# A change to a kernel

A Trainium2 kernel in raw Bass. Each change is traced through the code before it is run; then its result is given, and at the end why.

## The inputs

From the reference program:

~~~python
kernel_name = 'mk_early_fusion_d2_tok_img768_r4_2f24eb'
~~~

The reference program's inputs, by name, type and shape:

~~~text
x: float32 [32, 64, 64, 3]
txt: float32 [32, 128, 192]
L0_tok_W: float32 [768, 192]
L0_tok_b: float32 [192]
L0_tok_pos_emb: float32 [16, 192]
L0_attn_Wq: float32 [192, 768]
L0_attn_Wk: float32 [192, 768]
L0_attn_Wv: float32 [192, 768]
L0_attn_pool_W: float32 [3, 64, 64]
L0_attn_pool_b: float32 [3, 64]
L0_attn_pool_g: float32 [3, 64]
L0_attn_pool_be: float32 [3, 64]
L0_attn_exp_W: float32 [3, 64, 64]
L0_attn_exp_b: float32 [3, 64]
L0_attn_exp_g: float32 [3, 64]
L0_attn_exp_be: float32 [3, 64]
L0_attn_Wo: float32 [768, 192]
L0_attn_bo: float32 [192]
L0_ffn_norm_scale: float32 [192]
L0_ffn_gate_w: float32 [16, 192]
L0_ffn_gate_b: float32 [16]
L0_ffn_mlp1_w: float32 [16, 768, 192]
L0_ffn_mlp1_b: float32 [16, 768]
L0_ffn_mlp2_w: float32 [16, 192, 384]
L0_ffn_mlp2_b: float32 [16, 192]
L1_attn_Wqkv: float32 [576, 192]
L1_attn_Wproj: float32 [192, 192]
L1_attn_bproj: float32 [192]
L1_attn_s_q: float32 []
L1_attn_s_k: float32 []
L1_attn_s_v: float32 []
L1_attn_s_attn: float32 []
L1_attn_s_after: float32 []
L1_ffn_v_w: float32 [192]
L1_ffn_v_b: float32 []
L1_ffn_gate_w: float32 [192, 8]
L1_ffn_gate_b: float32 [8]
L1_ffn_w1: float32 [8, 192, 768]
L1_ffn_b1: float32 [8, 768]
L1_ffn_w2: float32 [8, 768, 192]
L1_ffn_b2: float32 [8, 192]
L1_ffn_out_w: float32 [2, 192]
L1_ffn_out_b: float32 [192]
L1_ffn_bk_scale: float32 [192]
~~~

## The kernel

This version passes the check below. Parts that the changes do not touch are left out, as marked.

~~~python
from contextlib import ExitStack
import numpy as np
import concourse.bass as bass
from concourse import mybir
from concourse.alu_op_type import AluOpType as ALU
F32 = mybir.dt.float32
BF16 = mybir.dt.bfloat16
I32 = mybir.dt.int32
U32 = mybir.dt.uint32
ACT = mybir.ActivationFunctionType
AX = mybir.AxisListType.X
P = 128
B, N, NIMG = 32, 144, 16
D = 192
DC = D // 2
TOK = B * N
NT = TOK // P
LN_EPS = 1e-5
NH, HD = 12, 64
# ... lines 20 to 23 left out
NPOOL = N // POOL
TPOOL = B * NPOOL
NPT = -(-TPOOL // P)
E0, K0, I0 = 16, 4, 384
E1, K1, I1 = 8, 2, 768
SLOT0 = (TOK * K0 + E0 * (P - 1)) // P
# ... lines 30 to 35 stand in the diff
def later(i, ring):
    return not isinstance(i, int) or i >= ring
def pipelined(eng, count, unroll, *stages):
    lag = max(s[0] for s in stages)
    first = unroll * (-(-(lag + 2 * unroll) // unroll))
    if count <= first or (count - first) < 2 * unroll:
        first = count
    last = first + (count - first) // unroll * unroll
# ... lines 44 to 55 left out
class Model:
    def __init__(self, nc, ins, out, ctx):
        self.nc, self.ins, self.out, self.ctx = nc, ins, out, ctx
        self.finished = []
        self.var_raw, self.var_raws = ctx.enter_context(nc.semaphore('var_raw')), 0
        self.passed = ctx.enter_context(nc.semaphore('passed'))
    def sb(self, ctx, name, shape, dt=F32):
        return ctx.enter_context(self.nc.sbuf_tensor(name, shape, dt))
    def psum(self, ctx, name, shape, dt=F32):
        return ctx.enter_context(self.nc.psum_tensor(name, shape, dt))
    def sem(self, ctx, name):
# ... lines 67 to 73 left out
    def sems(self, ctx, prefix, names):
        return [self.sem(ctx, f"{prefix}_{n}") for n in names.split()]
def embed(m, ctx, h, posb):
    nc, ins = m.nc, m.ins
# ... lines 78 to 83 left out
        loaded, posb_ready, emb_mm, emb_done, h0_text, h0_img, h_in = m.sems(
            c, "em", "loaded posb_ready emb_mm emb_done h0_text h0_img h_in")
# ... lines 86 to 102 left out
            def _(act):
                act.dma_start(m.h0.rearrange("(b n) d -> b n d", n=N)[:, NIMG:, :], ins["txt"]).then_inc(h0_text, 16)
            @block.tensor
            def _(pe):
                pe.wait_ge(loaded, 64)
                for g in range(4):
                    for k in range(6):
                        mm = pe.matmul(ps[:, g, 0:D], patches[:, k, g * P:(g + 1) * P], tok_w[:, k, :],
                                       start=(k == 0), stop=(k == 5))
                    mm.then_inc(emb_mm, 1)
            @block.vector
            def _(dve):
                dve.wait_ge(loaded, 64)
                dve.tensor_tensor(posb[:], posb[:], tok_b[:], ALU.add).then_inc(posb_ready, 1)
                dve.wait_ge(posb_ready, 1)
                for g in range(4):
                    dve.wait_ge(emb_mm, g + 1)
                    dve.tensor_tensor(emb[:, g, :], ps[:, g, 0:D], posb[:], ALU.add).then_inc(emb_done, 1)
def constants(m, ctx):
    nc, ins = m.nc, m.ins
# ... lines 123 to 130 left out
    with ExitStack() as c:
        mean = m.sb(c, "w_mean", [P, 12])
# ... lines 133 to 137 left out
        loaded, done, step = m.sems(c, "ct", "loaded done step")
        with nc.Block() as block:
            @block.sync
            def _(sp):
                for t, name in ((m.ident, "ident"), (m.mlp_w, "mlp_w"), (m.mlp_g, "mlp_g"),
                                (m.mlp_be, "mlp_be"), (braw, "mlp_b")):
                    sp.dma_start(t[:], ins[name]).then_inc(loaded, 16)
            @block.gpsimd
            def _(pool):
                pool.memset(m.half[:], -0.5).then_inc(done, 1)
                pool.memset(m.ones3[:], 1.0).then_inc(done, 1)
                pool.memset(m.eps[:], LN_EPS).then_inc(done, 1)
# ... lines 150 to 175 left out
def layernorm_T(m, h, xT, tag, xpT=None):
    nc = m.nc
    with ExitStack() as c:
        stats = m.sb(c, tag + "stats", [P, NT, 6])
        mean = m.sb(c, tag + "mean", [P, NT])
        var = m.sb(c, tag + "var", [P, NT])
        tmp = m.sb(c, tag + "tmp", [P, NT])
        rstd = m.sb(c, tag + "rstd", [P, NT])
        xn = m.sb(c, tag + "xn", [P, 2, D])
        tp = m.psum(c, tag + "tp", [P, 2, 512])
        stat, step, var_ok, std_ok, xn_ok, tp_ok, xT_ok, xp_ok = m.sems(
            c, tag, "stat step var_ok std_ok xn_ok tp_ok xT_ok xp_ok")
        with nc.Block() as block:
# ... lines 189 to 209 left out
            def _(pe):
                def turn(i, s):
                    pe.wait_ge(xn_ok, i + 1)
                    if later(i, 2):
                        pe.wait_ge(xT_ok, i - 1)
                    for k in range(2):
                        mm = pe.transpose(tp[0:DC, s, k * P:(k + 1) * P], xn[:, s, k * DC:(k + 1) * DC], m.ident[:])
                    mm.then_inc(tp_ok, 1)
                pipelined(pe, NT, 2, (0, turn))
            @block.scalar
            def _(act):
                act.wait_ge(step, MOMENTS)
                act.activation(tmp[:], var[:], ACT.Sqrt, bias=m.eps[:, 0:1]).then_inc(std_ok, 1)
                def copy(i, s):
                    act.wait_ge(tp_ok, i + 1)
                    act.sem_inc(m.passed, 1)
                    act.activation(xT[:, :, bass.ds(i * P, P)],
                                   tp[0:DC, s, 0:2 * P].rearrange("p (c n) -> p c n", c=2), ACT.Copy).then_inc(xT_ok, 1)
                pipelined(act, NT, 2, (0, copy))
MOMENTS = 6
def moments(m, dve, stats, mean, var, tmp, step):
# ... lines 231 to 236 left out
    link(dve.tensor_tensor(mean[:], even, odd, ALU.add))
    link(dve.tensor_tensor(tmp[:], even, odd, ALU.subtract))
    link(dve.tensor_scalar(mean[:], mean[:], 0.5, None, ALU.mult))
# ... lines 240 to 243 left out
    dve.wait_ge(m.var_raw, m.var_raws)
    link(dve.tensor_scalar(var[:], var[:], 1.0 / D, None, ALU.mult))
def keys(m, xT, wk, kpT):
    with ExitStack() as c:
        ex = m.sb(c, "k_exp", [P, 2, HP, N])
# ... lines 249 to 266 stand in the diff
                def project(b, s):
                    if later(b, 2):
                        pe.wait_ge(k_ok, b - 1)
                    pe_project(pe, ps, s, wk, xT, b).then_inc(mm_ok, 1)
                pipelined(pe, B, 2, (0, project))
            @block.scalar
            def _(act):
                def exp(b, s):
                    act.wait_ge(mm_ok, b + 1)
                    if later(b, 2):
                        act.wait_ge(k_ok, b - 1)
                    act.activation(ex[:, s].rearrange("p (g h) n -> p g (h n)", g=2), proj(s), ACT.Exp).then_inc(exp_ok, 1)
                pipelined(act, B, 2, (0, exp))
# ... lines 280 to 300 left out
def mlp(m, tag, stage, src, dst, tiles, pairs):
    with ExitStack() as c:
# ... lines 303 to 305 left out
        rstd = m.sb(c, tag + "rstd", [P, 3, NH])
# ... lines 307 to 310 left out
        x0_ok, x1_ok, mm_ok, sq_ok, ss_ok, eps_ok, rstd_ok, z_ok, tp0_ok, tp1_ok, g0_ok, g1_ok, pair_ok = m.sems(
            c, tag, "x0_ok x1_ok mm_ok sq_ok ss_ok eps_ok rstd_ok z_ok tp0_ok tp1_ok g0_ok g1_ok pair_ok")
        tp_ok, g_ok = (tp0_ok, tp1_ok), (g0_ok, g1_ok)
        with m.nc.Block() as block:
# ... lines 315 to 364 left out
            def _(act):
# ... lines 366 to 377 left out
                def gelu(i, s):
                    for a in range(2):
# ... lines 380 to 383 left out
                        to = g[:, s, 3 * a:3 * a + 3, :] if pairs else dst[:, 3 * a:3 * a + 3, bass.ds(i * P, P)]
# ... lines 385 to 391 left out
            def _(pool):
                pool.memset(sq[:, :, :, HD:], HD * LN_EPS).then_inc(eps_ok, 1)
                def rsqrt(i, s):
                    pool.wait_ge(ss_ok, 2 * i + 2)
                    if later(i, 3):
                        pool.wait_ge(z_ok, 2 * i - 4)
                    pool.tensor_tensor(rstd[:, s], ss[:, s], m.half[:], ALU.pow).then_inc(rstd_ok, 1)
                pipelined(pool, tiles, 3, (0, rsqrt))
def pooled_state(m, kcT, xpT, wv, ksum):
    with ExitStack() as c:
# ... lines 402 to 405 left out
        loaded, scaled, sums, k_mm, v_mm, k_ok, v_ok, stored = m.sems(
            c, "pl", "loaded scaled sums k_mm v_mm k_ok v_ok stored")
        rows = [min(P, TPOOL - P * i) for i in range(NPT)]
# ... lines 409 to 441 left out
            def _(act):
                for i, r in enumerate(rows):
                    act.wait_ge(k_mm, i + 1)
                    act.activation(kt[0:r, i].rearrange("p (a h) n -> p a (h n)", a=2), kps[0:r, i % 2, :, 0:384],
                                   ACT.Copy).then_inc(k_ok, 1)
            @block.sync
            def _(sp):
                sp.dma_start(wv[:], m.ins["attn_wv"]).then_inc(loaded, 16)
                for i, r in enumerate(rows):
                    sp.wait_ge(k_ok, i + 1)
                    sp.dma_start(m.kv_rows[i * P:i * P + r, 0:A0], kt[0:r, i].rearrange("p h n -> p (h n)")).then_inc(stored, 16)
                    sp.wait_ge(v_ok, i + 1)
                    sp.dma_start(m.kv_rows[i * P:i * P + r, A0:], vt[0:r, i, :]).then_inc(stored, 16)
                sp.wait_ge(stored, 32 * NPT)
def linear_attention(m, xT, wq, ksum, aT):
    with ExitStack() as c:
# ... lines 458 to 476 left out
        arrived = m.sems(c, "la_kv", "in0 in1")
        split = lambda t: t.rearrange("p (g h) n -> p g (h n)", g=2)
        with m.nc.Block() as block:
            @block.sync
            def _(sp):
# ... lines 482 to 484 left out
                def load(b, s):
# ... lines 486 to 565 left out
            def _(dve):
# ... lines 567 to 597 left out
                def result(b, s):
                    dve.wait_ge(rb_ok, b + 1)
                    dve.wait_ge(num_mm, b + 1)
                    dve.tensor_tensor(aT[:, :, bass.ds(b * N, N)].rearrange("p (g h) n -> p g h n", g=2),
                                      nps[:, :, 0:3 * N].rearrange("p g (h n) -> p g h n", n=N),
                                      rb[:, s].rearrange("p (g h) n -> p g h n", g=2), ALU.mult).then_inc(out_ok, 1)
# ... lines 604 to 610 stand in the diff
        w = m.sb(c, tag + "w", [P, chunks, D])
        bias = m.sb(c, tag + "b", [P, D])
        ps = m.psum(c, tag + "ps", [P, 2, 512])
        loaded, h_in, x_ok, hb_ok, mm_ok, h_ok, stat = m.sems(c, tag, "loaded h_in x_ok hb_ok mm_ok h_ok stat")
        with m.nc.Block() as block:
            @block.sync
            def _(sp):
                sp.dma_start(w[:], m.ins[w_name]).then_inc(loaded, 16)
                sp.dma_start(bias[:], m.ins[b_name]).then_inc(loaded, 16)
                if from_h0:
                    sp.dma_start(h[:], m.h0.rearrange("(t p) d -> p t d", p=P)).then_inc(h_in, 16)
            @block.gpsimd
            def _(pool):
                pool.wait_ge(loaded, 32)
                if from_h0:
                    pool.wait_ge(h_in, 16)
                pipelined(pool, NT, 2, (0, lambda i, s: pool.tensor_tensor(
                    h[:, i, :], h[:, i, :], bias[:], ALU.add).then_inc(hb_ok, 1)))
            @block.scalar
            def _(act):
                def stage_in(i, s):
                    if later(i, 2):
                        act.wait_ge(mm_ok, i - 1)
                        act.sem_inc(m.passed, 1)
                    act.activation(x[:, s], srcT[:, :, bass.ds(i * P, P)], ACT.Copy).then_inc(x_ok, 1)
                pipelined(act, NT, 2, (0, stage_in))
            @block.tensor
            def _(pe):
                pe.wait_ge(loaded, 32)
                def dense(i, s):
                    pe.wait_ge(x_ok, i + 1)
                    if later(i, 2):
                        pe.wait_ge(h_ok, i - 1)
                    for k in range(chunks):
                        mm = pe.matmul(ps[:, s, 0:D], x[:, s, k, :], w[:, k, :], start=(k == 0), stop=(k == chunks - 1))
                    mm.then_inc(mm_ok, 1)
# ... lines 647 to 658 left out
def normalised(m, tag, stats, mean, rstd, inv=None):
# ... lines 660 to 678 left out
            def _(act):
                act.wait_ge(step, MOMENTS)
                act.activation(tmp[:], var[:], ACT.Sqrt, bias=m.eps[:, 0:1]).then_inc(std_ok, 1)
                if inv is not None:
                    act.wait_ge(step, MOMENTS + 3)
                    act.activation(tmp[:], var[:], ACT.Sqrt, bias=m.eps[:, 0:1]).then_inc(std_ok, 1)
def gates(m, tag, h, mean, rstd, inv, G, cols, w_name, b_name):
    with ExitStack() as c:
# ... lines 687 to 694 left out
        loaded, x_ok, t_ok, tp_ok, tT_ok, mm_ok, g_ok = m.sems(c, tag, "loaded x_ok t_ok tp_ok tT_ok mm_ok g_ok")
        with m.nc.Block() as block:
            @block.sync
            def _(sp):
                sp.dma_start(w[:], m.ins[w_name]).then_inc(loaded, 16)
                sp.dma_start(bias[:], m.ins[b_name]).then_inc(loaded, 16)
                sp.dma_start(scale[:], m.ins["norm_scale"]).then_inc(loaded, 16)
            @block.vector
            def _(dve):
                dve.wait_ge(loaded, 48)
                def norm(i, s):
                    if later(i, 4):
                        dve.wait_ge(tp_ok, i - 3)
                    to, done = (tr, t_ok) if inv is None else (x, x_ok)
# ... lines 709 to 738 left out
            def _(act):
                def copy(i, s):
                    act.wait_ge(tp_ok, i + 1)
                    if later(i, 4):
                        act.wait_ge(mm_ok, i - 3)
                    act.activation(tT[:, s], tp[0:DC, s, 0:2 * P].rearrange("p (c n) -> p c n", c=2), ACT.Copy).then_inc(tT_ok, 1)
                pipelined(act, NT, 4, (0, copy))
def route(m, tag, G, E, K, tiles, slots, weight, comb, expert):
    with ExitStack() as c:
        sb = lambda name, shape, dt=F32: m.sb(c, tag + name, shape, dt)
        rank, cmp_, sel, tot, run, pos, gk = (sb(n, [P, E, NT]) for n in ("rank", "cmp", "sel", "tot", "run", "pos", "gk"))
# ... lines 750 to 762 left out
        loaded, step, sel_ok, mm_ok, e_ok = m.sems(c, tag, "loaded step sel_ok mm_ok e_ok")
        half = E // 2
        with m.nc.Block() as block:
            @block.sync
            def _(sp):
                sp.dma_start(first_mask[:], m.ins["mask%d" % E]).then_inc(loaded, 16)
                sp.dma_start(tri[:], m.ins["tri"]).then_inc(loaded, 16)
                sp.dma_start(ones[:], m.ins["ones"]).then_inc(loaded, 16)
                sp.dma_start(steps_of[:], m.ins["steps"]).then_inc(loaded, 16)
                sp.dma_start(jrow[:], m.ins["jrow"][:, 0:tiles]).then_inc(loaded, 16)
            @block.tensor
            def _(pe):
                pe.wait_ge(loaded, 80)
                pe.wait_ge(sel_ok, 1)
                for a, w in enumerate((tri, ones)):
                    for q in range(2):
                        mm = pe.matmul(ps[:, 2 * a + q, 0:half * NT], w[:],
                                       sel[:, q * half:(q + 1) * half, :].rearrange("p e t -> p (e t)"), start=True, stop=True)
                mm.then_inc(mm_ok, 1)
            @block.scalar
            def _(act):
                act.wait_ge(sel_ok, 2)
                act.activation(gk[:], gk[:], ACT.Exp).then_inc(e_ok, 1)
                act.activation(top[:], top[:], ACT.Exp).then_inc(e_ok, 1)
            @block.vector
            def _(dve):
# ... lines 789 to 811 left out
                dve.sem_inc(sel_ok, 1)
# ... lines 813 to 819 left out
                dve.wait_ge(mm_ok, 1)
# ... lines 821 to 832 left out
                link(dve.tensor_tensor(pos[:], pos[:], base[:].unsqueeze(2).to_broadcast([P, E, NT]), ALU.add))
# ... lines 834 to 837 left out
                for k in range(K):
                    link(dve.scalar_tensor_tensor(out=cmp_[:], in0=rank[:], scalar=float(k), in1=pos[:],
                                                  op0=ALU.is_equal, op1=ALU.mult))
                    link(dve.tensor_reduce(slot_f[:, k, :], cmp_[:].rearrange("p e t -> p t e"), AX, ALU.add))
                    link(dve.tensor_copy(slots[:, :, k], slot_f[:, k, :]))
                link(dve.tensor_tensor(past[:], jrow[:].unsqueeze(2).to_broadcast([1, tiles, E]),
                                       end[0:1, :].unsqueeze(1).to_broadcast([1, tiles, E]), ALU.is_ge))
                link(dve.tensor_reduce(ex_f[:], past[:], AX, ALU.add))
# ... lines 846 to 906 stand in the diff
        aT = m.sb(c, tag + "aT", [P, 2, C, P])
        y = m.sb(c, tag + "y", [P, 2, D])
        xps = m.psum(c, tag + "xps", [P, XB, 512])
# ... lines 910 to 917 stand in the diff
            @block.sync
            def _(sp):
# ... lines 920 to 935 stand in the diff
                def turn_x(i, s):
                    pe.wait_ge(arrived[s], landed(i, s, 4))
                    if later(i, XB):
                        pe.wait_ge(xT_ok, i - XB + 1)
                    for k in range(2):
                        mm = pe.transpose(xps[0:DC, s % XB, k * P:(k + 1) * P], xin[:, s, k * DC:(k + 1) * DC], m.ident[:])
                    mm.then_inc(xp_ok, 1)
                def up(i, s, half):
                    s %= 2
                    if half == 0:
                        pe.wait_ge(xT_ok, i + 1)
                        if later(i, 2):
                            pe.wait_ge(lin_ok if gated else a_ok, i - 1)
# ... lines 949 to 953 left out
                    mm.then_inc((h0_ok, h1_ok)[half], 1)
                def turn_a(i, s):
                    s %= 2
                    pe.wait_ge(a_ok, i + 1)
                    if later(i, 1):
                        pe.wait_ge(aT_ok, i * AB)
                    for k in range(C):
                        mm = pe.transpose(aps[:, k // 3, (k % 3) * P:(k % 3 + 1) * P], a[:, s, k * P:(k + 1) * P], m.ident[:])
                    mm.then_inc(ap_ok, 1)
                def down(i, s):
                    s %= 2
                    pe.wait_ge(aT_ok, (i + 1) * AB)
                    if later(i, 1):
                        pe.wait_ge(y_ok, i)
# ... lines 968 to 970 left out
                    mm.then_inc(y_mm, 1)
                expert_of = {}
                def look_up(use):
                    def fetch(i, s):
                        at = expert[0:1, i:i + 1] if isinstance(i, int) else expert[0:1, bass.ds(i, 1)]
                        expert_of[use] = pe.value_load(at, min_val=0, max_val=E - 1)
                    return fetch
                pipelined(pe, tiles, 4, (1, look_up("up")), (0, turn_x), (1, lambda i, s: up(i, s, 0)), (3, turn_a),
                          (1, lambda i, s: up(i, s, 1)), (3, look_up("down")), (3, down))
            @block.scalar
            def _(act):
# ... lines 982 to 987 left out
                def copy_a(i, s):
# ... lines 989 to 991 left out
                    act.activation(aT[:, s, 0:3, :], aps[:, 0, 0:HW].rearrange("p (c n) -> p c n", n=P),
                                   ACT.Copy).then_inc(aT_ok, 1)
                def squash(i, s):
                    act.wait_ge(glu_ok, i + 1)
                    if later(i, 2):
                        act.wait_ge(prod_ok, i - 1)
                    act.activation(sig[:, s, :], glu[:, s, :], ACT.Sigmoid, scale=1.702).then_inc(sig_ok, 1)
                def gelu(i, s):
                    act.wait_ge(h1_ok, i + 1)
                    if later(i, 2):
                        act.wait_ge(ap_ok, i - 1)
                    act.activation(a[:, s, :].rearrange("p (g n) -> p g n", g=2), hps[:, s, :, 0:HW],
                                   ACT.Gelu_apprx_tanh).then_inc(a_ok, 1)
                def copy_y(i, s):
                    act.wait_ge(y_mm, i + 1)
                    if later(i, 2):
                        act.wait_ge(stored[s], landed(i, s) - 16)
                    act.activation(y[:, s, :], yps[:, 0:D], ACT.Copy).then_inc(y_ok, 1)
                pipelined(act, tiles, 2, (0, copy_x), (3, copy_a), (1, squash if gated else gelu), (3, copy_y))
            @block.vector
            def _(dve):
                def gate(i, s):
                    dve.wait_ge(h0_ok, i + 1)
                    dve.tensor_scalar(glu[:, s, :], hps[:, s, 0, 0:HW], 7.0, None, ALU.min).then_inc(glu_ok, 1)
                    dve.wait_ge(sig_ok, i + 1)
                    dve.tensor_tensor(sig[:, s, :], glu[:, s, :], sig[:, s, :], ALU.mult).then_inc(prod_ok, 1)
                    dve.wait_ge(h1_ok, i + 1)
                    dve.tensor_scalar(lin[:, s, :], hps[:, s, 1, 0:HW], 7.0, -7.0, ALU.min, ALU.max).then_inc(lin_ok, 1)
                    dve.wait_ge(lin_ok, i + 1)
                    dve.wait_ge(prod_ok, i + 1)
                    if later(i, 2):
                        dve.wait_ge(ap_ok, i - 1)
                    dve.scalar_tensor_tensor(out=a[:, s, :], in0=lin[:, s, :], scalar=1.0, in1=sig[:, s, :],
                                             op0=ALU.add, op1=ALU.mult).then_inc(a_ok, 1)
                def copy_a(i, s):
                    dve.wait_ge(ap_ok, i + 1)
                    if later(i, 2):
                        dve.wait_ge(y_mm, i - 1)
# ... lines 1030 to 1059 stand in the diff
                def copy(i, s):
                    if later(i, 3):
                        act.wait_ge(tp_ok, i - 2)
                    act.sem_inc(m.passed, 1)
                    act.activation(cb[:, s, :], comb[:, i, 0:R], ACT.Copy).then_inc(cb_ok, 1)
                def rows_of(i, s):
                    act.wait_ge(tp_ok, i + 1)
                    if later(i, 3):
                        act.wait_ge(mm_ok, i - 2)
                    act.activation(cT[:, s, :], tp[0:R, s, 0:P], ACT.Copy).then_inc(cT_ok, 1)
                pipelined(act, NT, 3, (0, copy), (1, rows_of))
            @block.tensor
            def _(pe):
                pe.wait_ge(rows_ok, 1)
                def turn(i, s):
                    pe.wait_ge(cb_ok, i + 1)
                    if later(i, 3):
                        pe.wait_ge(cT_ok, i - 2)
                    pe.transpose(tp[0:R, s, 0:P], cb[:, s, :], m.ident[:]).then_inc(tp_ok, 1)
                def dense(i, s):
                    pe.wait_ge(cT_ok, i + 1)
                    if later(i, 3):
# ... lines 1082 to 1113 stand in the diff
                            dve.wait_ge(chain, i * (K - 1) + k)
                        dve.scalar_tensor_tensor(out=h[:, i, :], in0=g[:, s, k, :], scalar=weight[:, k, bass.ds(i, 1)],
                                                 in1=h[:, i, :], op0=ALU.mult, op1=ALU.add
                                                 ).then_inc(chain if k < K - 1 else used, 1)
# ... lines 1118 to 1124 stand in the diff
def quantised_attention(m, xT, oT):
    LAST = slice(N - 32, N)
    VC = QH * 32
    with ExitStack() as c:
        sb = lambda name, shape, dt=F32: m.sb(c, "qa_" + name, shape, dt)
# ... lines 1130 to 1132 left out
        inv = sb("inv", [P, 6])
        mul = sb("mul", [P, 4])
        magic = sb("magic", [P, 1])
        xs = sb("xs", [DC, 2, 2, N])
# ... lines 1137 to 1146 left out
        (loaded, const, xs_ok, q_mm, r_ok, rc_ok, qk_ok, v_mm, rv_ok, rvc_ok, v_ok, s_mm, rs_ok, rsc_ok, s_ok, o_mm, ro_ok,
         roc_ok, o_ok, magic_ok) = m.sems(
            c, "qa", "loaded const xs_ok q_mm r_ok rc_ok qk_ok v_mm rv_ok rvc_ok v_ok s_mm rs_ok rsc_ok s_ok o_mm ro_ok "
            "roc_ok o_ok magic_ok")
        with m.nc.Block() as block:
            @block.sync
            def _(sp):
                sp.dma_start(wqk[:], m.ins["q_wqk"]).then_inc(loaded, 16)
                sp.dma_start(wv[:], m.ins["q_wv"]).then_inc(loaded, 16)
                sp.dma_start(sc[:], m.ins["q_scales"]).then_inc(loaded, 16)
# ... lines 1157 to 1173 left out
            def _(pe):
# ... lines 1175 to 1195 left out
                def scores(b, p):
# ... lines 1197 to 1199 left out
                    for h in range(QH):
                        ch, j = h // 4, h % 4
                        at = slice(32 * j, 32 * j + QD)
# ... lines 1203 to 1208 left out
                def outputs(b, p):
# ... lines 1210 to 1213 left out
                    for h in range(QH):
                        ch, j = h // 4, h % 4
                        to = ops_[32 * j:32 * j + 32, ch * N:(ch + 1) * N]
                        pe.matmul(to, v[:, p, h * 32:(h + 1) * 32], s[:, p, j, ch * N:(ch + 1) * N],
                                  start=True, stop=False, tile_position=(0, 32 * j))
                        at = slice(32 * j, 32 * j + 32)
# ... lines 1220 to 1301 left out
        sb = lambda name, shape: m.sb(ctx, "sp_" + name, shape)
# ... lines 1303 to 1311 left out
        self.sq_ok, self.rec_ok, self.cur_ok, self.d_ok = m.sems(ctx, "sp", "sq_ok rec_ok cur_ok d_ok")
# ... lines 1313 to 1321 left out
                def _(sp):
                    sp.dma_start(sign[:], m.ins["sign"]).then_inc(sign_ok, 16)
                    sp.wait_ge(vT_ok, 1)
                    sp.dma_start(m.v_row.rearrange("(t p) -> t p", p=P), vT[:]).then_inc(there, 16)
                    sp.wait_ge(there, 16)
                    for k in range(2):
                        sp.dma_start(raw[k * B:(k + 1) * B, :], m.v_row.rearrange("(b n) -> b n", n=N)).then_inc(raw_ok, 16)
                @block.tensor
                def _(pe):
                    pe.wait_ge(step, 2)
                    pe.transpose(ps[0:NT, 0:P], v[:], m.ident[:]).then_inc(vp_ok, 1)
# ... lines 1333 to 1379 left out
                def _(sp):
                    sp.wait_ge(rev_ok, 1)
                    sp.dma_start(back[:], rev[B:2 * B]).then_inc(back_ok, 16)
                    sp.wait_ge(q_ok, 1)
                    sp.dma_start(m.f_row.rearrange("(b n) c -> b n c", n=N), q[:]).then_inc(q_there, 16)
                    sp.wait_ge(q_there, 16)
                    sp.dma_start(f[:], m.f_row.rearrange("(t p) c -> t p c", p=P)).then_inc(f_in, 16)
                @block.tensor
                def _(pe):
                    pe.wait_ge(f_in, 16)
                    for k in range(2):
                        pe.transpose(fp[:, k, 0:NT], f[:, :, k], m.ident[0:NT, 0:NT]).then_inc(f_mm, 1)
# ... lines 1392 to 1412 left out
                    link(dve.memset(feats[:, :, 2], 1.0))
                    for k in range(2):
                        dve.wait_ge(f_mm, k + 1)
                        link(dve.tensor_copy(feats[:, :, k], fp[:, k, 0:NT]))
def model(nc, ins, out, stop=None):
# ... lines 1418 to 1433 stand in the diff
            ksum = m.sb(attn, "ksum", [P, B, HP])
            pooling = attn.enter_context(ExitStack())
            xpT = m.sb(pooling, "xpT", [DC, 2, TPOOL])
            with ExitStack() as c:
                h = m.sb(c, "h_in", [P, NT, D])
# ... lines 1439 to 1441 left out
            with ExitStack() as c:
                kcT = m.sb(c, "kcT", [P, HP, NPT * P])
                with ExitStack() as k:
                    kp3 = m.sb(k, "kp3", [P, HP, NPT * P])
                    kp2 = m.sb(k, "kp2", [P, HP, TOK // 4])
# ... lines 1447 to 1473 left out
        mean, rstd, inv = (m.sb(ctx, n, [P, NT]) for n in ("ln_mean", "ln_rstd", "rms_inv"))
        normalised(m, "n1", stats, mean, rstd, inv)
        with ExitStack() as moe:
            slots = m.sb(moe, "slots0", [P, NT, K0], U32)
            weight = m.sb(moe, "weight0", [P, K0, NT])
            comb = m.sb(moe, "comb0", [P, NT, E0])
            expert = m.sb(moe, "expert0", [1, SLOT0], I32)
            with ExitStack() as r:
                G = m.sb(r, "logits0", [P, E0, NT])
                gates(m, "g0", m.h, mean, rstd, inv, G, E0, "gate_w0", "gate_b0")
# ... lines 1484 to 1492 stand in the diff
        with ExitStack() as c:
            xT = m.sb(c, "x1T", [DC, 2, TOK])
            layernorm_T(m, m.h, xT, "l1")
            oT = m.sb(c, "oT", [P, QC, TOK])
            quantised_attention(m, xT, oT)
            project(m, "pr1", oT, QC, "q_wproj", "q_bproj", m.h, stats, False)
        if stop == "h3":
            return store_h(m)
        normalised(m, "n2", stats, mean, rstd)
        with ExitStack() as moe:
            slots = m.sb(moe, "slots1", [P, NT, K1], U32)
            weight = m.sb(moe, "weight1", [P, K1, NT])
            comb = m.sb(moe, "comb1", [P, NT, E1 + 3])
            expert = m.sb(moe, "expert1", [1, SLOT1], I32)
            w1 = m.sb(moe, "w1_1", [DC + 1, E1, 2, 768])
            w2 = m.sb(moe, "w2_1", [P, E1, I1 // P, D])
            green = Spectral(m, moe, 2 * SLOT1)
            with ExitStack() as r:
                G = m.sb(r, "logits1", [P, E1 + 1, NT])
# ... lines 1512 to 1522 stand in the diff
        with m.nc.Block() as block:
            @block.sync
            def _(sp):
                sp.dma_start(m.out.rearrange("(t p) d -> p t d", p=P), m.h[:]).then_inc(done, 16)
                sp.wait_ge(done, 16)
def clear(m, t):
    with ExitStack() as c:
        done = m.sem(c, "cleared")
        with m.nc.Block() as block:
            @block.vector
            def _(dve):
                dve.memset(t, 0.0).then_inc(done, 1)
                dve.wait_ge(done, 1)
def dump(m, what):
    with ExitStack() as c:
        done = m.sem(c, "dumped")
        with m.nc.Block() as block:
            @block.sync
            def _(sp):
                at = 0
                for t, p, n in what:
                    sp.dma_start(m.out[at:at + p, 0:n], t[:].rearrange("p a b -> p (a b)")).then_inc(done, 16)
                    at += p
                sp.wait_ge(done, 16 * len(what))
def arrange(x, txt, **w):
    f = lambda a: np.ascontiguousarray(a, dtype=np.float32)
    rows = lambda a, p=P: f(np.broadcast_to(np.asarray(a), (p,) + np.asarray(a).shape))
# ... lines 1550 to 1576 left out
    up = np.asarray(w["L0_ffn_mlp1_w"]).transpose(2, 0, 1)
    up = np.concatenate([up[:, :, 0::2], up[:, :, 1::2]], axis=2)
# ... lines 1579 to 1591 left out
    o["q_wproj"] = f(proj.reshape(QC, P, D).transpose(1, 0, 2))
    o["q_bproj"] = rows(w["L1_attn_bproj"])
    o["q_scales"] = f(np.stack([np.broadcast_to(np.asarray(w["L1_attn_s_" + k]), (P,)) for k in ("q", "k", "v", "attn", "after")]
                             + [(np.arange(P) % 32 >= 32 - (N - P)).astype(np.float32)], 1))
    o["gate_w1"] = chunk(np.concatenate([np.asarray(w["L1_ffn_gate_w"]), np.asarray(w["L1_ffn_v_w"])[:, None]], 1), 2)
    o["gate_b1"] = rows(np.concatenate([np.asarray(w["L1_ffn_gate_b"]), np.asarray(w["L1_ffn_v_b"]).reshape(1)]))
    o["w1_1"] = with_bias(np.asarray(w["L1_ffn_w1"]).transpose(1, 0, 2), np.asarray(w["L1_ffn_b1"]))
    o["w2_1"] = f(np.asarray(w["L1_ffn_w2"]).reshape(E1, I1 // P, P, D).transpose(2, 0, 1, 3))
    o["ga1_rows"] = f(np.concatenate([np.asarray(w["L1_ffn_b2"]), np.asarray(w["L1_ffn_out_w"]), np.asarray(w["L1_ffn_out_b"])[None]]))
    o["ga1_times"] = f(np.concatenate([np.ones((E1, D), np.float32), np.tile(np.asarray(w["L1_ffn_bk_scale"]), (3, 1))]))
    for e in (E0, E1):
        o["mask%d" % e] = f(np.broadcast_to(np.arange(NT) > 0, (P, e, NT)))
# ... lines 1604 to 1609 stand in the diff
    return o
def with_bias(w, b):
    out = np.zeros((DC + 1, w.shape[1], 2, w.shape[2]), np.float32)
    out[:DC] = w.reshape(2, DC, w.shape[1], w.shape[2]).transpose(1, 2, 0, 3)
    out[DC, :, 1] = b
    return out
def kernel(**inputs):
# ... lines 1617 to 1620 left out
    ins = {k[3:]: nc.dram_tensor(k, a.shape, mybir.dt.from_np(a.dtype), kind="ExternalInput").ap() for k, a in arrays.items()}
# ... lines 1622 to 1625 left out
~~~

## The check

Each version is built for the chip and then run in the instruction-level simulator with its race detector on. The run must end, and the outputs must be finite and agree with the reference within bounds. A version can fail by a data race, a semaphore race, a deadlock, NaN or inf, wrong values, a read of memory that it has not written, or a refusal by the build. The simulator fills memory that was never written with NaN and refuses most reads of bytes that still belong to an earlier tile. The race detector takes semaphore waits and drains, with what follows from them, as order. Queue order serves between TensorE's matmuls and transposes, except in the row-tile case below; on another engine it does not order a compute instruction's write after an earlier compute instruction's read, whatever the distance. It also counts as data races, when nothing orders them, two engines on one PSUM bank and 32-partition quadrant, reads included; two matmuls from different row tiles of one tiling mode into one bank and quadrant; and two Pool instructions in which different Q7 cores both read or both write the same 16 partitions, the cores being counted from each operand's start partition. A wait on an engine's compute instruction covers its earlier compute instructions. Most reads of SBUF or PSUM bytes last written under another tensor's name are refused, padding included.

## Change 1, to the kernel above

~~~diff
--- before.py
+++ after.py
@@ -30,6 +30,7 @@
 SLOT1 = (TOK * K1 + E1 * (P - 1)) // P
 SLOT0 += SLOT0 % 2
 SLOT1 += SLOT1 % 2
+PITCH = D + 16
 QH, QD = 12, 16
 QC = QH // 4
 CSLOT = 32
@@ -249,18 +250,24 @@
         kf = m.sb(c, "k_feat", [P, 2, HP, N])
         ps = m.psum(c, "k_ps", [P, 2, 2, 512])
         loaded, mm_ok, exp_ok, min_ok, k_ok, kp_ok = m.sems(c, "ky", "loaded mm_ok exp_ok min_ok k_ok kp_ok")
-        xs_all = m.xs.rearrange("(c p n) d -> c p n d", p=P, n=8)
         proj = lambda s: ps[:, s, :, 0:3 * N]
         with m.nc.Block() as block:
             @block.sync
             def _(sp):
                 sp.dma_start(wk[:], m.ins["attn_wk"]).then_inc(loaded, 16)
-                sp.wait_ge(m.zeroed, 1)
-                for k in range(SLOT0 // 8):
-                    sp.dma_start(xs_all[k], m.zero[:].unsqueeze(1).to_broadcast([P, 8, D])).then_inc(m.xs_zero, 16)
+                sp.dma_start(m.unused[:], m.ins["unused"]).then_inc(m.empty_in, 16)
+                sp.wait_ge(m.zeroed, 2)
+                for n, xs in enumerate(m.xs):
+                    for c8 in range((SLOT0, SLOT1)[n] // 8):
+                        rows = xs.rearrange("(c n p) d -> c p n d", p=P, n=8)[c8]
+                        sp.dma_start(rows[:, :, 0:D + 1],
+                                     m.empty[:, n].unsqueeze(1).to_broadcast([P, 8, D + 1])).then_inc(m.xs_zero, 16)
             @block.gpsimd
             def _(pool):
-                pool.memset(m.zero[:], 0.0).then_inc(m.zeroed, 1)
+                pool.memset(m.empty[:], 0.0).then_inc(m.zeroed, 1)
+                pool.wait_ge(m.zeroed, 1)
+                pool.wait_ge(m.empty_in, 16)
+                pool.tensor_copy(m.empty[:, :, D].bitcast(U32), m.unused[:]).then_inc(m.zeroed, 1)
             @block.tensor
             def _(pe):
                 pe.wait_ge(loaded, 16)
@@ -604,7 +611,7 @@
                 pipelined(dve, B, 2, (0, elu), (1, result), (0, divide))
                 dve.wait_ge(out_ok, B)
 def landed(i, s, ring=2):
-    return (i - s) * (16 // ring) + 16
+    return (i - s) * 16 // ring + 16
 def project(m, tag, srcT, chunks, w_name, b_name, h, stats, from_h0):
     with ExitStack() as c:
         x = m.sb(c, tag + "x", [P, 2, chunks, P])
@@ -846,61 +853,75 @@
                 link(dve.tensor_scalar(ex_f[:], ex_f[:], float(E - 1), None, ALU.min))
                 link(dve.tensor_copy(expert[:], ex_f[:]))
 RING = 6
-def scatter(m, tag, h, mean, rstd, inv, slots, K, loads):
+def scatter(m, tag, xs, h, mean, rstd, inv, slots, K, loads):
     with ExitStack() as c:
         x = m.sb(c, tag + "x", [P, RING,  D])
-        row = m.sb(c, tag + "row", [P, RING, D])
+        row = m.sb(c, tag + "row", [P, RING, K, D + 1])
+        place = m.sb(c, tag + "place", [P, NT, K], U32)
         scale = m.sb(c, tag + "scale", [P, D])
         at = m.sb(c, tag + "at", [P, RING, K], U32)
-        x_ok, h_ok, row_ok, at_ok, loaded, scale_in = m.sems(c, tag, "x_ok h_ok row_ok at_ok loaded scale_in")
+        x_ok, h_ok, row_ok, at_ok, loaded, scale_in, place_ok, rep_ok = m.sems(
+            c, tag, "x_ok h_ok row_ok at_ok loaded scale_in place_ok rep_ok")
         sent = m.sems(c, tag, "sent0 sent1 sent2 sent3 sent4 sent5")
         with m.nc.Block() as block:
             @block.sync
             def _(sp):
                 sp.dma_start(scale[:], m.ins["norm_scale"]).then_inc(scale_in, 16)
+                sp.dma_start(place[:], m.ins["place%d" % K]).then_inc(scale_in, 16)
                 for to, name in loads:
                     sp.dma_start(to, m.ins[name]).then_inc(loaded, 16)
                 sp.wait_ge(loaded, 16 * len(loads))
             @block.vector
             def _(dve):
-                dve.wait_ge(scale_in, 16)
+                dve.wait_ge(scale_in, 32)
                 def prepare(i, s):
                     if later(i, RING):
                         dve.wait_ge(sent[s], (i - s) * 16 * K // RING)
                     dve.sem_inc(m.passed, 1)
                     dve.tensor_copy(at[:, s, :], slots[:, i, :]).then_inc(at_ok, 1)
-                    to, done = (row, row_ok) if inv is None else (x, x_ok)
+                    dve.tensor_copy(row[:, s, :, D].bitcast(U32), place[:, i, :]).then_inc(place_ok, 1)
+                    to, done = (row[:, :, 0, 0:D], row_ok) if inv is None else (x, x_ok)
                     dve.tensor_scalar(to[:, s, :], h[:, i, :], mean[:, bass.ds(i, 1)], rstd[:, bass.ds(i, 1)],
                                       ALU.subtract, ALU.mult).then_inc(done, 1)
                     if inv is not None:
                         dve.wait_ge(x_ok, i + 1)
-                        dve.scalar_tensor_tensor(out=row[:, s, :], in0=x[:, s, :], scalar=inv[:, bass.ds(i, 1)],
+                        dve.scalar_tensor_tensor(out=row[:, s, 0, 0:D], in0=x[:, s, :], scalar=inv[:, bass.ds(i, 1)],
                                                  in1=scale[:], op0=ALU.mult, op1=ALU.mult).then_inc(row_ok, 1)
                         dve.tensor_tensor(h[:, i, :], h[:, i, :], x[:, s, :], ALU.add).then_inc(h_ok, 1)
                 pipelined(dve, NT, RING, (0, prepare))
                 if inv is not None:
                     dve.wait_ge(h_ok, NT)
+            @block.scalar
+            def _(act):
+                def repeat(i, s):
+                    act.wait_ge(row_ok, i + 1)
+                    act.activation(row[:, s, 1:, 0:D], row[:, s, 0:1, 0:D].to_broadcast([P, K - 1, D]),
+                                   ACT.Copy).then_inc(rep_ok, 1)
+                pipelined(act, NT, RING, (0, repeat))
             @block.gpsimd
             def _(pool):
-                pool.wait_ge(m.xs_zero, SLOT0 // 8 * 16)
+                pool.wait_ge(m.xs_zero, (SLOT0 + SLOT1) // 8 * 16)
                 def send(i, s):
-                    pool.wait_ge(row_ok, i + 1)
+                    pool.wait_ge(rep_ok, i + 1)
                     pool.sem_inc(m.passed, 1)
                     pool.wait_ge(at_ok, i + 1)
                     pool.sem_inc(m.passed, 1)
+                    pool.wait_ge(place_ok, i + 1)
+                    pool.sem_inc(m.passed, 1)
                     for k in range(K):
-                        pool.indirect_dma_start(out=m.xs, out_offset=bass.IndirectOffsetOnAxis(ap=at[:, s, k:k + 1], axis=0),
-                                                in_=row[:, s, :], in_offset=None).then_inc(sent[s], 16)
+                        pool.indirect_dma_start(out=xs, out_offset=bass.IndirectOffsetOnAxis(ap=at[:, s, k:k + 1], axis=0),
+                                                in_=row[:, s, k, :], in_offset=None).then_inc(sent[s], 16)
                 pipelined(pool, NT, RING, (0, send))
                 for s in range(RING):
                     pool.wait_ge(sent[s], 16 * K * (NT // RING))
-def experts(m, tag, E, C, gated, tiles, w1, w2, expert, beside=None):
+def experts(m, tag, xs, E, C, gated, tiles, w1, w2, expert, beside=None):
     I = C * P
     HW = 384
     AB = -(-C // 3)
     XB = 2 if AB == 1 else 1
     with ExitStack() as c:
-        xin = m.sb(c, tag + "xin", [P, 4, D])
+        xin = m.sb(c, tag + "xin", [P, 4, D + 1])
+        at = m.sb(c, tag + "at", [P, 8], U32)
         xT = m.sb(c, tag + "xT", [P, 2, 2, P])
         a = m.sb(c, tag + "a", [P, 2, I])
         glu, lin, sig = ((m.sb(c, tag + n, [P, 2, HW]) for n in ("glu", "lin", "sig")) if gated else (None,) * 3)
@@ -910,8 +931,8 @@
         hps = m.psum(c, tag + "hps", [P, 2, 2, 512])
         aps = m.psum(c, tag + "aps", [P, AB, 512])
         yps = m.psum(c, tag + "yps", [P, 512])
-        ones_ok, xp_ok, xT_ok, h0_ok, h1_ok, glu_ok, sig_ok, lin_ok, prod_ok, a_ok, ap_ok, aT_ok, y_mm, y_ok = m.sems(
-            c, tag, "ones_ok xp_ok xT_ok h0_ok h1_ok glu_ok sig_ok lin_ok prod_ok a_ok ap_ok aT_ok y_mm y_ok")
+        ones_ok, xp_ok, xT_ok, h0_ok, h1_ok, glu_ok, sig_ok, lin_ok, prod_ok, a_ok, ap_ok, aT_ok, y_mm, y_ok, at_ok = m.sems(
+            c, tag, "ones_ok xp_ok xT_ok h0_ok h1_ok glu_ok sig_ok lin_ok prod_ok a_ok ap_ok aT_ok y_mm y_ok at_ok")
         arrived = m.sems(c, tag, "in0 in1 in2 in3")
         stored = m.sems(c, tag, "out0 out1")
         with m.nc.Block() as block:
@@ -920,16 +941,30 @@
                 def load(i, s):
                     if later(i, 4):
                         sp.wait_ge(xp_ok, i - 3)
-                    sp.dma_start(xin[:, s, :], m.xs[bass.ds(i * P, P), :]).then_inc(arrived[s], 16)
-                def store(i, s):
-                    sp.wait_ge(y_ok, i + 1)
-                    sp.dma_start(m.ys[bass.ds(i * P, P), :], y[:, s % 2, :]).then_inc(stored[s % 2], 16)
-                pipelined(sp, tiles, 4, (0, load), (6, store))
-                for s in range(2):
-                    sp.wait_ge(stored[s], 16 * (tiles // 2))
+                        sp.wait_ge(at_ok, i - 3)
+                    sp.dma_start(xin[:, s, :], xs[bass.ds(i * P, P), 0:D + 1]).then_inc(arrived[s], 16)
+                pipelined(sp, tiles, 4, (0, load))
             @block.gpsimd
             def _(pool):
                 pool.memset(xT[DC:DC + 1, :, 1, :], 1.0).then_inc(ones_ok, 1)
+                pool.wait_ge(ones_ok, 1)
+                def places(i, s):
+                    pool.wait_ge(arrived[s % 4], landed(i, s % 4, 4))
+                    pool.sem_inc(m.passed, 1)
+                    if later(i, 8):
+                        pool.wait_ge(stored[s % 2], (i - 8 - s % 2) * 8 + 16)
+                        pool.sem_inc(m.passed, 1)
+                    pool.tensor_copy(at[:, s:s + 1], xin[:, s % 4, D:].bitcast(U32)).then_inc(at_ok, 1)
+                def store(i, s):
+                    pool.wait_ge(y_ok, i + 1)
+                    pool.sem_inc(m.passed, 1)
+                    pool.wait_ge(at_ok, i + 1)
+                    pool.sem_inc(m.passed, 1)
+                    pool.indirect_dma_start(out=m.ys, out_offset=bass.IndirectOffsetOnAxis(ap=at[:, s:s + 1], axis=0),
+                                            in_=y[:, s % 2, :], in_offset=None).then_inc(stored[s % 2], 16)
+                pipelined(pool, tiles, 8, (5, store), (0, places))
+                for s in range(2):
+                    pool.wait_ge(stored[s], 16 * (tiles // 2))
             @block.tensor
             def _(pe):
                 pe.wait_ge(ones_ok, 1)
@@ -1030,30 +1065,34 @@
                     dve.tensor_copy(aT[:, s, 3:6, :], aps[:, 1, 0:HW].rearrange("p (c n) -> p c n", n=P)).then_inc(aT_ok, 1)
                 pipelined(dve, tiles, 2, *([(1, gate)] if gated else [
                     (0, lambda i, s: beside(dve, i, 0)), (3, copy_a), (0, lambda i, s: beside(dve, i, 1))]))
-def gather(m, tag, h, slots, weight, comb, E, K, extra, stats=None):
+def gather(m, tag, h, weight, comb, E, K, extra, stats=None):
     R = E + extra
     with ExitStack() as c:
         g = m.sb(c, tag + "g", [P, RING,  K, D])
-        at = m.sb(c, tag + "at", [P, RING, K], U32)
         cb = m.sb(c, tag + "cb", [P, 3, R])
         cT = m.sb(c, tag + "cT", [R, 3, P])
         rows = m.sb(c, tag + "rows", [R, D])
         times = m.sb(c, tag + "times", [R, D])
         tp = m.psum(c, tag + "tp", [P, 3, 512])
         ps = m.psum(c, tag + "ps", [P, 3, 512])
-        at_ok, cb_ok, tp_ok, cT_ok, mm_ok, chain, bias_ok, used, stat, loaded, rows_ok, stored = m.sems(
-            c, tag, "at_ok cb_ok tp_ok cT_ok mm_ok chain bias_ok used stat loaded rows_ok stored")
+        cb_ok, tp_ok, cT_ok, mm_ok, chain, bias_ok, used, stat, loaded, rows_ok, stored = m.sems(
+            c, tag, "cb_ok tp_ok cT_ok mm_ok chain bias_ok used stat loaded rows_ok stored")
         here = m.sems(c, tag, "g0 g1 g2 g3 g4 g5")
         with m.nc.Block() as block:
             @block.sync
             def _(sp):
                 sp.dma_start(rows[:], m.ins[tag + "_rows"]).then_inc(loaded, 16)
                 sp.dma_start(times[:], m.ins[tag + "_times"]).then_inc(loaded, 16)
+                def fetch(i, s):
+                    if later(i, RING):
+                        sp.wait_ge(used, i - RING + 1)
+                    sp.dma_start(g[:, s], m.ys[bass.ds(i * P * K, P * K), :].rearrange("(p k) d -> p k d", k=K)
+                                 ).then_inc(here[s], 16)
+                def store(i, s):
+                    sp.wait_ge(used, i + 1)
+                    sp.dma_start(m.out[bass.ds(i * P, P), :], h[:, i, :]).then_inc(stored, 16)
+                pipelined(sp, NT, RING, (0, fetch), *([(4, store)] if stats is None else []))
                 if stats is None:
-                    def store(i, s):
-                        sp.wait_ge(used, i + 1)
-                        sp.dma_start(m.out[bass.ds(i * P, P), :], h[:, i, :]).then_inc(stored, 16)
-                    pipelined(sp, NT, 3, (0, store))
                     sp.wait_ge(stored, 16 * NT)
             @block.scalar
             def _(act):
@@ -1082,32 +1121,14 @@
                         pe.wait_ge(bias_ok, i - 2)
                     pe.matmul(ps[:, s, 0:D], cT[:, s, :], rows[:], start=True, stop=True).then_inc(mm_ok, 1)
                 pipelined(pe, NT, 3, (0, turn), (1, dense))
-            @block.gpsimd
-            def _(pool):
-                def fetch(i, s):
-                    pool.wait_ge(at_ok, i + 1)
-                    pool.sem_inc(m.passed, 1)
-                    if later(i, RING):
-                        pool.wait_ge(used, i - RING + 1)
-                        pool.sem_inc(m.passed, 1)
-                    for k in range(K):
-                        pool.indirect_dma_start(out=g[:, s, k, :], out_offset=None, in_=m.ys,
-                                                in_offset=bass.IndirectOffsetOnAxis(ap=at[:, s, k:k + 1], axis=0)
-                                                ).then_inc(here[s], 16)
-                pipelined(pool, NT, RING, (0, fetch))
             @block.vector
             def _(dve):
                 dve.wait_ge(loaded, 32)
                 dve.tensor_tensor(rows[:], rows[:], times[:], ALU.mult).then_inc(rows_ok, 1)
-                def index(i, s):
-                    if later(i, RING):
-                        dve.wait_ge(here[s], (i - s) * 16 * K // RING)
-                    dve.sem_inc(m.passed, 1)
-                    dve.tensor_copy(at[:, s, :], slots[:, i, :]).then_inc(at_ok, 1)
                 def add(i, s):
                     dve.wait_ge(mm_ok, i + 1)
                     dve.tensor_tensor(h[:, i, :], ps[:, s % 3, 0:D], h[:, i, :], ALU.add).then_inc(bias_ok, 1)
-                    dve.wait_ge(here[s], (i - s) * 16 * K // RING + 16 * K)
+                    dve.wait_ge(here[s], landed(i, s, RING))
                     dve.wait_ge(bias_ok, i + 1)
                     for k in range(K):
                         if k:
@@ -1118,7 +1139,7 @@
                     if stats is not None:
                         dve.wait_ge(used, i + 1)
                         dve.bn_stats(stats[:, i, :], h[:, i, :]).then_inc(stat, 1)
-                pipelined(dve, NT, RING, (0, index), (4, add))
+                pipelined(dve, NT, RING, (0, add))
                 if stats is not None:
                     dve.wait_ge(stat, NT)
 MAGIC = 12582912.0
@@ -1418,16 +1439,17 @@
     with ExitStack() as ctx:
         m = Model(nc, ins, out, ctx)
         m.h0 = nc.dram_tensor("h0", [TOK, D], F32).ap()
-        m.xs = nc.dram_tensor("slot_rows", [SLOT0 * P, D], F32).ap()
-        m.ys = nc.dram_tensor("slot_out", [SLOT0 * P, D], F32).ap()
+        m.xs = [nc.dram_tensor("slot_rows%d" % n, [tiles * P, PITCH], F32).ap() for n, tiles in ((0, SLOT0), (1, SLOT1))]
+        m.ys = nc.dram_tensor("expert_out", [TOK * K0 + P, D], F32).ap()
         m.v_row = nc.dram_tensor("v_row", [TOK], F32).ap()
         m.f_row = nc.dram_tensor("f_row", [TOK, 2], F32).ap()
         m.kv_rows = nc.dram_tensor("kv_rows", [TPOOL, 2 * A0], F32).ap()
         constants(m, ctx)
         region = m.sb(ctx, "region", [P, 2, TOK])
         xT = region[0:DC]
-        m.zero = m.sb(ctx, "zero", [P, D])
-        m.zeroed, m.xs_zero = m.sems(ctx, "xs", "zeroed zero")
+        m.empty = m.sb(ctx, "empty", [P, 2, D + 1])
+        m.unused = m.sb(ctx, "unused", [P, 2], U32)
+        m.zeroed, m.empty_in, m.xs_zero = m.sems(ctx, "xs", "zeroed empty_in zero")
         m.h = region[:].rearrange("p c n -> p (c n)")[:, 0:NT * D].rearrange("p (t d) -> p t d", d=D)
         stats = m.sb(ctx, "stats", [P, NT, 6])
         with ExitStack() as attn:
@@ -1484,9 +1506,9 @@
                 route(m, "r0", G, E0, K0, SLOT0, slots, weight, comb, expert)
             w1 = m.sb(moe, "w1_0", [DC + 1, E0, 2, 768])
             w2 = m.sb(moe, "w2_0", [P, E0, I0 // P, D])
-            scatter(m, "sc0", m.h, mean, rstd, inv, slots, K0, [(w1[:], "w1_0"), (w2[:], "w2_0")])
-            experts(m, "x0", E0, I0 // P, True, SLOT0, w1, w2, expert)
-            gather(m, "ga0", m.h, slots, weight, comb, E0, K0, 0, stats)
+            scatter(m, "sc0", m.xs[0], m.h, mean, rstd, inv, slots, K0, [(w1[:], "w1_0"), (w2[:], "w2_0")])
+            experts(m, "x0", m.xs[0], E0, I0 // P, True, SLOT0, w1, w2, expert)
+            gather(m, "ga0", m.h, weight, comb, E0, K0, 0, stats)
         if stop == "h2":
             return store_h(m)
         m.recycle()
@@ -1512,11 +1534,11 @@
                 gates(m, "g1", m.h, mean, rstd, None, G, E1 + 1, "gate_w1", "gate_b1")
                 route(m, "r1", G, E1, K1, SLOT1, slots, weight, comb, expert)
                 green.start(G, E1)
-            scatter(m, "sc1", m.h, mean, rstd, None, slots, K1, [(w1[:], "w1_1"), (w2[:], "w2_1")])
-            experts(m, "x1", E1, I1 // P, False, SLOT1, w1, w2, expert,
+            scatter(m, "sc1", m.xs[1], m.h, mean, rstd, None, slots, K1, [(w1[:], "w1_1"), (w2[:], "w2_1")])
+            experts(m, "x1", m.xs[1], E1, I1 // P, False, SLOT1, w1, w2, expert,
                     lambda dve, i, part: green.step(dve, 2 * i + part, part))
             green.finish(comb[:, :, E1:])
-            gather(m, "ga1", m.h, slots, weight, comb, E1, K1, 3)
+            gather(m, "ga1", m.h, weight, comb, E1, K1, 3)
 def store_h(m):
     with ExitStack() as c:
         done = m.sem(c, "stored_h")
@@ -1604,6 +1626,10 @@
     o["tri"] = f(np.triu(np.ones((P, P)), 1))
     o["ones"] = np.ones((P, P), np.float32)
     o["steps"] = rows(np.arange(NT, dtype=np.float32) * P)
+    for k in (K0, K1):
+        o["place%d" % k] = (np.arange(TOK, dtype=np.uint32)[:, None] * k + np.arange(k, dtype=np.uint32)).reshape(
+            NT, P, k).transpose(1, 0, 2).copy()
+    o["unused"] = np.arange(P, dtype=np.uint32)[:, None] + np.array([[TOK * K0, TOK * K1]], np.uint32)
     o["jrow"] = np.arange(SLOT0, dtype=np.float32)[None]
     alt = np.where(np.arange(N) % 2 == 0, 1.0, -1.0)
     o["sign"] = rows(alt, 2 * B)
~~~

### Trace

1. Hunks in order.
   - Constants: `PITCH = D + 16` (208).
   - `keys`: fills both slot arrays from `m.empty`; `zeroed` now reaches 2; new `empty_in`.
   - `landed`: `16 // ring` becomes `* 16 // ring`.
   - `scatter`: `row` becomes [P,6,K,193]; new `place`, `place_ok`, `rep_ok`; new ACT copy.
   - `experts`: `xin` is 193 wide; new `at` [P,8], `at_ok`; stores move from SP to indirect Pool DMAs into `m.ys`.
   - `gather`: indirect Pool reads become one plain SP load per tile; `at`, `at_ok` go.
   - `model`: two `xs`, `ys` of TOK*K0+P rows, `empty`, `unused`; calls updated.
   - `arrange`: `place4`, `place2`, `unused`.

2. Sizes. SLOT0 = (18432+2032)//128 = 159, made even: 160. SLOT1 = (9216+1016)//128 = 79, made 80. NT = 36. Fills: 20 + 10 DMAs, 480 increments; `pool.wait_ge(m.xs_zero, (SLOT0 + SLOT1) // 8 * 16)` is 480. The rearrangement `(c n p)` takes 1024 rows a chunk: 20480/1024 = 20 and 10240/1024 = 10. The counts agree.

3. Fill data. Is `m.empty` written before the fill? Memset gives `zeroed` 1; Pool waits for that and for `empty_in` 16, then copies `unused` into column D, giving 2; SP waits for 2. Integers reach 18559, below 2^24, so an fp32 path is exact. Rows hold 192 zeros and an index of 18432+p (layer 0) or 9216+p (layer 1). Both are inside `ys`, which has 18560 rows. Closed.

4. `landed`. For ring 4, i=9, s=1: 8*16//4+16 = 48, the third landing. For ring 6, i=35, s=5: 30*16//6+16 = 96, the sixth. The old form would give 2 per step for ring 6, so the change is needed. Floor division on loop values already stands in `(i - s) * 16 * K // RING`. Closed.

5. `scatter`, row ring. At i=6, s=0, K=4, DVE waits `sent[0]` for 6*64//6 = 64, all four sends of tile 0. Can ACT overwrite a row still being sent? It waits `row_ok` 7, which DVE raises after that wait, so the order follows. Can DVE overwrite the row ACT is copying? The sends of tile 0 waited `rep_ok` 1, so `sent[0]` carries ACT's read too. Pool waits `rep_ok`, `at_ok`, `place_ok` for i+1, covering all 193 columns. The ACT operand is SBUF to SBUF with K-1 = 3 or 1 copies. `scale_in` 32 covers both loads. Closed.

6. `place`. Element [p,t,k] is (t*128+p)*K+k, at most 18431 for K=4. `gather` reads rows i*P*K onward as `(p k) d -> p k d`: row (128i+p)*K+k. They match, and every one is written because every token has K slots.
   The indirect target `xs` is 208 wide while its source has 193 elements. The row pitch is that of `xs`, and the load takes `0:D + 1`, so columns 193 to 207 need not be read. Whether the builder accepts unequal widths is not shown by the printed lines.

7. Space in the layer-0 scatter: `row` takes 6*4*193*4 = 18528 bytes against 4608. With x 4608, place 576, scale 768, at 96 the block takes 24576; the old experts block took about 22032. The growth of the layer-0 stage's peak is about 3.3 KB; the constants' shapes are left out, so no total can be formed.

8. `experts`, Pool loop, unroll 8: `store(t-5)`, then `places(t)`. Memset on partition 96 is done by another Q7 core than the one that later writes partition 96 of `at`; `pool.wait_ge(ones_ok, 1)` orders them, as the Trainium skill's GPSIMD page demands. `places(8)` waits `stored[0]` for 0*8+16 = 16: store 0 landed, so `at[:, 0]` is free. `places(9)` waits `stored[1]` 16. Middle, i=84, s=4: (76)*8+16 = 624 = 39*16, stores 0 to 76 even. Right. `load(4)` waits `xp_ok` 1 and `at_ok` 1, so xin slot 0 has both readers done.

9. Can this deadlock? `copy_y(i)` waits for store i-2, issued at Pool turn i+3 after `places(i+2)`. That needs load i+2, which needs `turn_x(i-2)` and `places(i-2)`. Neither needs `copy_y(i)`. PE's `turn_x(i+3)` precedes `down(i)` and needs `places(i-1)`, which needs at most store i-6. No cycle. The end wait is 16*80 and 16*40 on each semaphore. Closed.

10. Is one `stored` semaphore shared by stores in flight? Store i needs `y_ok` i+1, and `copy_y(i)` waited for store i-2. One DMA per parity is in flight. No semaphore race.

11. Are two stores of opposite parity ever to the same DRAM rows? Earlier stores wrote disjoint slices `bass.ds(i * P, P)`. Now an unfilled slot on partition p always carries the same index, TOK*K+p. Two tiles whose partition p is unfilled write the same row. Layer 0 has 20480 slots for 18432 rows, so 2048 unfilled. Each expert leaves at most 127 in its last tile, and tiles after the last expert are wholly empty. With average tails of about 64, roughly 1024 slots, eight whole tiles, remain at the end, say 152 to 159. Tiles 152 and 153 both write rows 18432 to 18559.

12. Does anything order store 153 after store 152? Pool issues 153 after `y_ok` 154 and `at_ok` 154. `copy_y(153)` waits `stored[1]` for store 151. `places(t)` waits go to i-8: at turn 157, before store 153 at turn 158, `places(157)` waits only for store 149. `down(153)` waits `y_ok` 153, which is ACT's copy of tile 152, not its store. So no wait on store 152 precedes store 153. The skill's DMA page says that two DMAs on one engine or queue are not ordered and only a completion semaphore orders them. The writes are unordered.

13. Does it matter to the values? `gather` never reads those rows, since its last row is TOK*K-1. The outputs would be right; only the detector can object. The K sends of `scatter` target one `xs` unordered, but at distinct rows, so a detector using actual rows accepts those and flags the dump rows.

14. `gather`: `fetch(6)` waits `used` 1, so add of tile 0 is done with slot 0. `here[0]` gets 16 per trip; `add(6)` waits 32. The stores at lag 4 wait `used` t-3; no cycle with `fetch`. The old `index` waits left with their buffer. `ys` is complete before: the experts' Pool waits for both `stored`. Closed.

15. Weighing. Slots, counts and values close. The fault met first is the unordered write of adjacent store DMAs to the shared dump rows of `ys`, harmless to the result but a DRAM race by the check's wording. The doubt is whether the detector follows indirect destinations row by row. The forecast is a data race.

Verdict before the run: it fails with a data race (chance of passing: 40 in 100).

### Result

The version failed with a data race.

~~~text
RaceCondition: Single-core race (core 0)
WRITE(expert_out) without proper synchronization with prior op WRITE(expert_out) that updates x0_out1 to 288, but this WRITE only waited on x0_out1 >= 272 since its last clear or decrement (18 increments before that are not counted). Both are SDMA packets (numbered per (queue, engine) ring, over the whole run, in the order their producers registered them): prior is packet #179 on SWDGE queue 0 (qPoolDynamic) engine 0; current is packet #180 on SWDGE queue 0 (qPoolDynamic) engine 0: same ring (engine 0), but no packet from #179 up to (not including) #180 carries DMB or WB, and a bit on the late [cut]
Prior Instruction I-7988 :  PL DMACopy out=[dt.float32@expert_out_set:[[192, 18560], [1, 192]]] in=[dt.float32@x0y_set+192:[[384, 128], [1, 192]], dt.uint32@x0at_set+3:[[8, 128], [1, 1]], R[Pool_last_index_7986]] queue=qPoolDynamic mode=Copy oob_is_err=True cce_op=AluOpType.bypass single_packet=False ant_dge_precooked=False  update:S[x0_out1]+=16
Current Instruction I-8014 :  PL DMACopy out=[dt.float32@expert_out_set:[[192, 18560], [1, 192]]] in=[dt.float32@x0y_set:[[384, 128], [1, 192]], dt.uint32@x0at_set+4:[[8, 128], [1, 1]], R[Pool_last_index_8012]] queue=qPoolDynamic mode=Copy oob_is_err=True cce_op=AluOpType.bypass single_packet=False ant_dge_precooked=False  update:S[x0_out0]+=16
~~~

## Trying a fix

Steps 11 and 12: at columns 3 and 4 are tiles 35 and 36. Store 35 brings x0_out1 to 18*16 = 288; store 36 inherited only 272, store 33's landing. The message is cut after the ring's missing barrier. Store i must wait for store i-1.

~~~diff
--- before.py
+++ after.py
@@ -961,4 +961,7 @@
                     pool.wait_ge(at_ok, i + 1)
                     pool.sem_inc(m.passed, 1)
+                    if later(i, 1):
+                        pool.wait_ge(stored[(s + 1) % 2], (i - 1 - (s + 1) % 2) * 8 + 16)
+                        pool.sem_inc(m.passed, 1)
                     pool.indirect_dma_start(out=m.ys, out_offset=bass.IndirectOffsetOnAxis(ap=at[:, s:s + 1], axis=0),
                                             in_=y[:, s % 2, :], in_offset=None).then_inc(stored[s % 2], 16)
~~~

Store 36 now waits for x0_out1 at (36-1-1)*8+16 = 288, and store 37 for x0_out0 at 304, its nineteenth landing. The next increment of the awaited semaphore is issued later on Pool, so no semaphore race arises. Store i-1 is already issued, so no cycle forms. No space is added. The same helper covers layer 1. The remaining risks are the extra `passed` increments and faults in the gather, which the first run had not reached. Chance of passing: 82 in 100.

The patched version passed the check.

The pass bears out the missing wait; the patched version was not run on a chip. The patch cures the fault but adds more order than needed: every store now waits for its predecessor's landing, also where the rows differ, so two stores never overlap. Separate dump rows for odd and even tiles, in `unused`, the fill and `ys`, would likely keep that overlap; no run tested it.

## Why change 1 failed

The deciding rule is on the Trainium skill's DMA page: the same ring or engine does not order the writes of two DMAs, and only the completion semaphore does. The earlier kernel needed no such wait, because its stores wrote disjoint slices, `m.ys[bass.ds(i * P, P), :]`.

On a chip, by the code, only the checker objects: token rows are unique, and `gather` reads `ys` below TOK*K only, so either write may win. Not run.

The trace in hindsight. The forecast was right. Steps 11 and 12 decided it: a shared dump row, then no wait on the preceding store. Step 11's "Tiles 152 and 153" rested on guessed average tails, and the slot layout is in left-out lines; the pair reported is an earlier one. The message names no row: that tiles 35 and 36 share a dump row is inferred from the token rows being unique. Step 8 takes the wait after the memset from the GPSIMD page, whose case is a Pool read of what another core wrote; here two cores both write, and it is the check's rule on such writes that asks for the wait. Step 15's doubt whether the detector works row by row is likely settled: the unordered sends of `scatter` and the earlier adjacent stores were not the pair named. Step 6's doubt about unequal widths is settled: the build accepted them. Step 7's old experts block comes to 22016 bytes by the printed shapes, not 22032, and nothing turns on it; its total stayed open, and the build found space, for the patched version too.

To carry over. When plain stores to disjoint slices become indirect stores, check whether any entries, padding included, can share a target row across DMAs. Where they can, the later store must be ordered after the full completion count of every earlier store that may write that row; here the wait on the store two earlier left out the one just before.
